# A change to a kernel

A Trainium2 kernel in raw Bass. Each change is traced through the code before it is run; then its result is given, and at the end why.

## The inputs

From the reference program:

~~~python
kernel_name = 'mk_macaron_d2_jaxref_r8_3252b5'
~~~

The reference program's inputs, by name, type and shape:

~~~text
L0_attn_x: float32 [16, 256, 128]
L0_attn_w_qkv: float32 [384, 128]
L0_attn_w_gated: float32 [128, 128]
L0_attn_w_proj: float32 [128, 128]
L0_attn_gn_weight: float32 [128]
L0_attn_gn_bias: float32 [128]
L0_ffn_rW1: float32 [128, 512]
L0_ffn_rb1: float32 [512]
L0_ffn_rW2: float32 [512, 512]
L0_ffn_rb2: float32 [512]
L0_ffn_rW3: float32 [512, 8]
L0_ffn_rb3: float32 [8]
L0_ffn_eW1: float32 [8, 128, 512]
L0_ffn_eb1: float32 [8, 512]
L0_ffn_eW2: float32 [8, 512, 128]
L0_ffn_eb2: float32 [8, 128]
L1_attn_w_qkv: float32 [384, 128]
L1_attn_w_proj: float32 [128, 128]
L1_attn_b_proj: float32 [128]
L1_ffn_wq: float32 [128, 128]
L1_ffn_wk: float32 [128, 128]
L1_ffn_wv: float32 [128, 128]
L1_ffn_wp: float32 [128, 128]
L1_ffn_wo: float32 [128, 128]
L1_ffn_ln1_g: float32 [128]
L1_ffn_ln1_b: float32 [128]
L1_ffn_ln2_g: float32 [128]
L1_ffn_ln2_b: float32 [128]
L1_ffn_sel_w: float32 [128, 32]
L1_ffn_keys: float32 [32, 128, 128]
L1_ffn_values: float32 [32, 128, 128]
~~~

## The kernel

This version passes the check below. Parts that the changes do not touch are left out, as marked.

~~~python
from contextlib import ExitStack
import numpy as np
import concourse.bass as bass
from concourse import mybir
F32 = mybir.dt.float32
BF16 = mybir.dt.bfloat16
U32 = mybir.dt.uint32
ALU = mybir.AluOpType
ACT = mybir.ActivationFunctionType
AX = mybir.AxisListType
P = 128
B, T, C = 16, 256, 128
TT = T // P
H, HD = 16, 8
QUAD = 4
E0, HID, CAP = 8, 512, 40
KH = HID // P
# ... lines 18 to 23 stand in the diff
class Ring:
    def __init__(self, psum, filled, emptied, per, banks):
# ... lines 26 to 28 left out
    def bank(self, item, k):
        return self.psum[:, (item[1] * self.per + k) % self.banks, :]
    def done(self, item, k):
        return self.nth(item, k) + self.banks
class Pool_:
# ... lines 34 to 40 left out
    def sb(self, name, shape, dt=F32):
        return self.ctx.enter_context(self.nc.sbuf_tensor(f"{self.tag}_{name}", shape, dt))
    def ps(self, name, shape, dt=F32):
        return self.ctx.enter_context(self.nc.psum_tensor(f"{self.tag}_{name}", shape, dt))
    def sem(self, name):
        self.sems.append(self.nc.alloc_semaphore(f"{self.tag}_{name}"))
        return self.sems[-1]
def steps(eng, first, last, step, lead=1, trail=1):
# ... lines 49 to 59 left out
def is_first(s, at=0):
# ... lines 61 to 63 left out
def before(item, n=1):
# ... lines 65 to 67 left out
def routed_ffn(nc, tag, x_sb, k, w):
    G, GT, NB = B // 2, 4, 2
    S = E0 * CAP
    SW, NW = 2 * CAP, E0 // 2
    W = GT * P
    x_g = x_sb[:, :, :].rearrange("p (g t) c -> p g t c", t=GT)
    with ExitStack() as ctx:
# ... lines 75 to 95 left out
        d = a.sb("d", [P, 2, GT * E0, CAP])
        g = a.sb("g", [P, 2, GT * E0, CAP])
# ... lines 98 to 114 stand in the diff
            if w.load is not None:
                w.load(sp)
        @block.tensor
        def _(pe):
# ... lines 119 to 233 left out
        def _(act):
# ... lines 235 to 246 left out
            def softmax_exp(it):
                act.wait_ge(lg_ready, it[0] + 1)
                nc.scalar.activation(ex[:, :, :], lg[:, :, :], ACT.Exp).then_inc(ex_ready, 1)
            def experts(it, routed):
                act.wait_ge(ea.filled, ea.nth(it, 0))
                nc.scalar.activation(xd[:, :, 0, :], ea.bank(it, 0)[:, 0:S].rearrange("p (e s) -> p e s", e=E0),
                                     ACT.Copy).then_inc(ea.emptied, 1)
                for e in range(0, E0, 2):
                    act.wait_ge(ea.filled, ea.nth(it, 1 + e // 2))
                    for j in range(KH):
                        last = nc.scalar.activation(hh[:, e, j, :], ea.bank(it, 1 + e // 2)[:, j * SW:(j + 1) * SW],
                                                    ACT.Relu, bias=w.eb1[:, e, j:j + 1])
                    last.then_inc(ea.emptied, 1)
                    if e == 2 and routed is not None:
                        softmax_exp(routed)
                act.wait_ge(ea.filled, ea.nth(it, 5))
                for e in range(4):
                    last = nc.scalar.activation(eot[:, :, e, :], ea.bank(it, 5)[:, e * P:e * P + SW]
                                                .rearrange("p (b s) -> p b s", b=NB), ACT.Identity,
# ... lines 266 to 276 stand in the diff
                if within(s, 0, G - 1):
                    route(it)
# ... lines 279 to 290 stand in the diff
                i = it[0]
                for t in range(GT):
# ... lines 293 to 310 left out
            def softmax_shift(it):
# ... lines 312 to 317 left out
                nc.vector.tensor_reduce(top[:, :], lg[:, :, :], AX.X, ALU.max).then_inc(top_ready, 1)
# ... lines 319 to 368 left out
            def hidden(it, e):
                dve.wait_ge(ev.filled, ev.nth(it, 1 + e // 2))
# ... lines 371 to 373 left out
                last.then_inc(ev.emptied, 1)
            def experts_first(it, routed):
                dve.wait_ge(ev.filled, ev.nth(it, 0))
                nc.vector.tensor_copy(xd[:, :, 1, :], ev.bank(it, 0)[:, 0:S].rearrange("p (e s) -> p e s", e=E0))\
                    .then_inc(ev.emptied, 1)
# ... lines 379 to 390 left out
            def experts_last(it):
                dve.wait_ge(ev.filled, ev.nth(it, 5))
                for e in range(4, E0):
                    last = nc.vector.tensor_scalar(eot[:, :, e, :], ev.bank(it, 5)[:, (e - 4) * P:(e - 4) * P + SW]
                                                   .rearrange("p (b s) -> p b s", b=NB), w.eb2[:, e:e + 1], None,
                                                   ALU.add)
# ... lines 397 to 407 stand in the diff
                xs = x_g[:, it[0], :, :].rearrange("p t c -> p (t c)")
                nc.vector.scalar_tensor_tensor(xs, ev.bank(it, 9), 0.5, xs, ALU.mult, ALU.add)\
                    .then_inc(ev.emptied, 1)
# ... lines 411 to 442 left out
        def _(pool):
            def ln_root(it):
                pool.wait_ge(ln_aggr, it[0] + 1)
                nc.gpsimd.tensor_tensor(veps[:, :], mv[:, :, 1], k.eps[:, 0:GT], ALU.add).then_inc(ln_veps, 1)
                pool.wait_ge(ln_veps, it[0] + 1)
                nc.gpsimd.tensor_tensor(rstd[:, :], veps[:, :], k.minus_half[:, 0:GT], ALU.pow).then_inc(ln_rstd, 1)
            def weigh(it):
                pool.wait_ge(d_ready, it[0] + 1)
                nc.gpsimd.tensor_tensor(g[:, it[1], :, :], d[:, it[1], :, :],
                                        sc[:, :, :].rearrange("p t e -> p (t e)").unsqueeze(2)
                                        .to_broadcast([P, GT * E0, CAP]), ALU.mult).then_inc(g_ready, 1)
            def step(it, inner=False):
                s = it[0]
                if is_first(s):
                    ln_root(it)
                if within(s, 0, G - 2):
                    ln_root(after(it))
                if within(s, 0, G - 1):
                    weigh(it)
            pool.wait_ge(k.loaded, k.loaded_count)
            steps(pool, 0, G - 1, step, lead=1, trail=1)
# ... lines 464 to 474 left out
        at = present.index(name)
# ... lines 476 to 478 left out
    def bank(self, it, name):
        return self.psum[:, self._place(it, name)[1] % self.banks, :]
    def done(self, it, name):
        return self.nth(it, name) + self.banks
class Pipeline:
# ... lines 484 to 497 left out
    def run(eng, step):
        steps(eng, 0, Pipeline.LAST, step, lead=3, trail=3)
def heads_of(v):
    def at(vm, par, t):
        whole = vm[:, par, t, :, :]
        return bass.AP(whole.tensor, whole.offset, [list(whole.ap[0]), [C + HD, QUAD], [QUAD * HD, H // QUAD], [1, HD]])
    return at(*v)
# ... lines 505 to 511 stand in the diff
            sp.wait_ge(stacked, i * STACKED)
            sp.sem_inc(passed, 1)
        sp.wait_ge(parts_ready, i + 1)
        sp.dma_start(scratch[par].rearrange("n c t -> c n t"), parts[:, par, :, :, :].rearrange("c n u t -> c (n u) t"))\
            .then_inc(bounced, 16)
        if not is_first(i) and not is_first(i, 1):
            sp.wait_ge(sr.filled, (i - 1) * H)
            sp.sem_inc(passed, 1)
        sp.wait_ge(bounced, i * 16 + 16)
        for first, run in RUNS:
            for dst, which, part, each in ((qs, 0, QSLOT[first], 0), (ks, 1, 0, 2 * P * T)):
# ... lines 523 to 528 stand in the diff
    x_b = x_sb[:, :, :].rearrange("p (b t) c -> p b t c", t=TT)
    AB = 4
    LAG = 2
    with ExitStack() as ctx:
        a = Pool_(nc, ctx, tag)
        w0, wp = a.sb("w0", [P, 6, C]), a.sb("wp", [P, C])
        rope, decay, group = a.sb("rope", [P, 4, T]), a.sb("decay", [P, H, T + P]), a.sb("group", [P, P])
# ... lines 536 to 538 left out
        xn = a.sb("xn", [P, TT, C])
        xt = a.sb("xt", [P, T])
# ... lines 541 to 547 stand in the diff
        gate, eg = a.sb("gate", [P, T]), a.sb("eg", [P, T])
        silu = a.sb("silu", [P, 2, T])
# ... lines 550 to 555 left out
        ob = a.sb("ob", [P, TT, C])
        y_ps = a.ps("y", [P, 2, 512])
        desk = Desk(a.ps("desk", [P, 2, 512]), a.sem("desk_filled"), a.sem("desk_emptied"),
                    [("gm", 3), ("v", 1), ("gv", 3), ("g", 1), ("o", 3), ("xt", 0), ("q", 0), ("k", 0)], 2)
# ... lines 560 to 570 stand in the diff
        def _(sp):
            for dst, src in ((w0[:, :, :], io["w0"].rearrange("p (n c) -> p n c", c=C)), (rope[:, :, :], io["rope"]),
# ... lines 573 to 579 stand in the diff
                pe.wait_ge(desk.emptied, desk.nth(it, name))
                return desk.bank(it, name)
            def attend_scores(it, n):
                h = (n % QUAD) * QUAD + n // QUAD
                pe.wait_ge(sr.emptied, sr.nth(it, n))
                out = sr.bank(it, n)
                nc.tensor.matmul(out[:, 0:T], ks[:, it[1], h, 0:P], qs[:, it[1], h, :], start=True, stop=True)
                nc.tensor.matmul(out[:, T:T + P], ks[:, it[1], h, P:T], qs[:, it[1], h, P:T], start=True,
                                 stop=True).then_inc(sr.filled, 1)
            def attend_values(it, n):
                r, j = n // QUAD, n % QUAD
                q = slice(j * QUAD * HD, (j + 1) * QUAD * HD)
                pe.wait_ge(sr.emptied, sr.done(it, n))
                nc.tensor.matmul(y_ps[q, it[1], 0:T], vm[:, it[1], 0, r, q], att[:, n % AB, 0:T],
                                 start=(r == 0), stop=False, skip_group_check=True)
                nc.tensor.matmul(y_ps[q, it[1], P:T], vm[:, it[1], 1, r, q], att[:, n % AB, T:T + P],
                                 start=False, stop=(r == QUAD - 1), skip_group_check=True).then_inc(av_done, 1)
# ... lines 597 to 655 left out
        def _(act):
            act.sem_inc(desk.emptied, 2)
            def taken(it, name):
                act.wait_ge(desk.filled, desk.nth(it, name))
                return desk.bank(it, name)
            def step(it, inner=False):
                new, prep, end = Pipeline.start(it), Pipeline.prepare(it), Pipeline.finish(it)
                if end:
                    bank = taken(it, "gm")
                    nc.scalar.activation(mean[:, :], bank[:, 0:1], ACT.Copy).then_inc(desk.emptied, 1)
                if prep:
                    bank = taken(it, "v")
                    for t in range(TT):
                        last = nc.scalar.activation(
                            heads_of((vm, prep[1], t)),
                            bank[:, t * P:(t + 1) * P].rearrange("p (j r d) -> p r j d", r=QUAD, d=HD), ACT.Copy)
                    last.then_inc(desk.emptied, 1)
                if end:
                    bank = taken(it, "gv")
                    nc.scalar.activation(var[:, :], bank[:, 0:1], ACT.Copy).then_inc(desk.emptied, 1)
                if prep:
                    bank = taken(it, "g")
                    if not is_first(prep[0]):
                        act.wait_ge(silu_ready, prep[0])
                    nc.scalar.activation(gate[:, :], bank[:, 0:T], ACT.Copy)
                    nc.scalar.activation(eg[:, :], bank[:, 0:T], ACT.Exp, scale=-1.0).then_inc(desk.emptied, 1)
                if end:
                    bank = taken(it, "o")
                    if not is_first(end[0]):
                        act.wait_ge(x_done, end[0])
                    nc.scalar.activation(ob[:, :, :].rearrange("p t c -> p (t c)"), bank[:, 0:T], ACT.Copy)\
                        .then_inc(desk.emptied, 1)
                if new:
                    bank = taken(it, "xt")
                    nc.scalar.activation(xt[:, :], bank[:, 0:T], ACT.Copy).then_inc(desk.emptied, 1)
                    for name, dst in (("q", qp), ("k", kp)):
                        bank = taken(it, name)
                        if not is_first(new[0]):
                            act.wait_ge(qk_ready, new[0] * 2)
                        nc.scalar.activation(dst[:, :, :].rearrange("p u t -> p (u t)"), bank, ACT.Copy)\
                            .then_inc(desk.emptied, 1)
            act.wait_ge(vm_zero, 1)
            Pipeline.run(act, step)
        @block.vector
        def _(dve):
            dve.sem_inc(sr.emptied, AB)
            nc.vector.memset(one[:, :], 1.0).then_inc(one_ready, 1)
            nc.vector.memset(vm[:, :, :, :, :].rearrange("p a b c d -> p (a b c d)"), 0.0).then_inc(vm_zero, 1)
            def turn(it, new, name):
                src, turned, u = (qp, qp_turned, 0) if name == "q" else (kp, kp_turned, 2)
                dve.wait_ge(desk.emptied, desk.done(it, name))
                nc.vector.tensor_tensor(src[:, :, :], src[:, :, :], rope[:, u:u + 2, :], ALU.mult).then_inc(turned, 1)
            def small(it, n):
                new, prep, end = Pipeline.start(it), Pipeline.prepare(it), Pipeline.finish(it)
                if end:
# ... lines 711 to 722 left out
                    if n == 7:
                        dve.wait_ge(y_rstd, b + 1)
                        nc.vector.tensor_tensor(ga[:, :], rstd_y[:, :], gnw[:, :], ALU.mult).then_inc(ga_ready, 1)
                        dve.wait_ge(ga_ready, b + 1)
                        nc.vector.scalar_tensor_tensor(nb[:, :], mean[:, :], ga[:, 0:1], gnb[:, :], ALU.mult,
                                                       ALU.subtract).then_inc(nb_ready, 1)
                        dve.wait_ge(nb_ready, b + 1)
                        nc.vector.tensor_scalar(yn[:, :], y_ps[:, par, 0:T], ga[:, 0:1], nb[:, 0:1], ALU.mult,
                                                ALU.subtract).then_inc(yn_ready, 1)
                        dve.wait_ge(yn_ready, b + 1)
# ... lines 733 to 767 left out
            def decayed(b, n):
                h = (n % QUAD) * QUAD + n // QUAD
                dve.wait_ge(sr.filled, sr.nth(b, n))
                if not (is_first(b[0]) and n < AB):
                    dve.wait_ge(av_done, b[0] * H + n - AB + 1)
                nc.vector.tensor_tensor(att[:, n % AB, :], sr.bank(b, n)[:, 0:T + P], decay[:, h, :], ALU.mult)\
                    .then_inc(sr.emptied, 1)
            def step(it, inner=False):
                b, end = Pipeline.attend(it), Pipeline.finish(it)
                if end:
                    dve.wait_ge(av_done, end[0] * H + H)
                for n in range(H):
# ... lines 780 to 782 left out
            dve.wait_ge(k.loaded, k.loaded_count)
            dve.wait_ge(loaded, LOADS)
# ... lines 785 to 790 stand in the diff
                    b, par = prep
                    pool.wait_ge(part1, b + 1)
                    nc.gpsimd.tensor_tensor(rest[:, :, :], qk[:, :, :], parts[:, par, 0, :, :], ALU.subtract)\
                        .then_inc(rest1, 1)
                    pool.wait_ge(part2, b + 1)
                    nc.gpsimd.tensor_tensor(parts[:, par, 2, :, :], rest[:, :, :], parts[:, par, 1, :, :],
                                            ALU.subtract).then_inc(parts_ready, 1)
                if end:
                    b = end[0]
                    pool.wait_ge(desk.emptied, desk.done(it, "gv"))
                    nc.gpsimd.tensor_tensor(veps_y[:, :], var[:, :], k.eps[:, 0:1], ALU.add).then_inc(y_veps, 1)
                    pool.wait_ge(y_veps, b + 1)
                    nc.gpsimd.tensor_tensor(rstd_y[:, :], veps_y[:, :], k.minus_half[:, 0:1], ALU.pow)\
                        .then_inc(y_rstd, 1)
# ... lines 805 to 815 left out
                if end:
                    b = end[0]
                    pool.wait_ge(desk.emptied, desk.done(it, "o"))
                    nc.gpsimd.tensor_tensor(x_b[:, b, :, :], x_b[:, b, :, :], ob[:, :, :], ALU.add).then_inc(x_done, 1)
                if prep:
                    b, par = prep
                    pool.wait_ge(eg2, b + 1)
                    if not is_first(b) and not is_first(b, 1):
                        pool.wait_ge(gated_ready, b - 1)
# ... lines 825 to 830 left out
            pool.wait_ge(k.loaded, k.loaded_count)
# ... lines 832 to 834 left out
    return (hs % QUAD) * QUAD + hs // QUAD
def layer1_weights(nc, a, io):
# ... lines 837 to 843 stand in the diff
    with ExitStack() as ctx:
# ... lines 845 to 852 stand in the diff
            sp.dma_start(wp[:, :, :], io["wp"]).then_inc(loaded, 16)
            sp.dma_start(w.selw[:, :], io["selw"]).then_inc(w.small_loaded, 16)
            sp.dma_start(w.ln[:, :], io["ln"]).then_inc(w.small_loaded, 16)
# ... lines 856 to 861 stand in the diff
                                 slots_of(scratch[u], run, 2 * P * C, C)).then_inc(stacked, 16)
            sp.dma_start(w.keys[:, :, :], io["keys"]).then_inc(w.experts_loaded, 16)
# ... lines 864 to 869 stand in the diff
            nc.vector.tensor_copy(parts[:, 0, :, :], wp[:, :, :]).then_inc(part1, 1)
            dve.wait_ge(part1, 1)
            nc.vector.tensor_tensor(rest[:, :, :], wp[:, :, :], parts[:, 0, :, :], ALU.subtract).then_inc(rest1, 1)
            dve.wait_ge(rest1, 1)
            nc.vector.tensor_copy(parts[:, 1, :, :], rest[:, :, :]).then_inc(part2, 1)
            dve.wait_ge(part2, 1)
            nc.vector.tensor_tensor(parts[:, 2, :, :], rest[:, :, :], parts[:, 1, :, :], ALU.subtract)\
                .then_inc(parts_ready, 1)
# ... lines 878 to 887 left out
def softmax_attention(nc, tag, x_sb, k, io, w=None, x2t_all=None, gates=None):
    rel = w is not None
    x_b = x_sb[:, :, :].rearrange("p (b t) c -> p b t c", t=TT)
    SB = 2 if rel else 4
    NR, RRS, AHEAD = 16, 8, 3
    with ExitStack() as ctx:
        a = Pool_(nc, ctx, tag)
        wq, wo = a.sb("wq", [P, 3, C]), a.sb("wo", [P, C])
        stats, mv = a.sb("stats", [P, TT, 6]), a.sb("mv", [P, TT, 2])
        veps, rstd = a.sb("veps", [P, TT]), a.sb("rstd", [P, TT])
# ... lines 898 to 904 stand in the diff
        zs = a.sb("zs", [P, 2, TT, H])
        pr = a.sb("pr", [P, 4, 2, T])
        pts = a.sb("pts", [P, 2, TT, QUAD, T])
        rz, rz8, rzb = a.sb("rz", [P, TT, H]), a.sb("rz8", [P, TT, H, HD]), a.sb("rzb", [P, T])
        yn, ob = a.sb("yn", [P, T]), a.sb("ob", [P, TT, C])
        if rel:
            src = a.sb("src", [P, B, TT, C])
            pe_t, turn = a.sb("pe", [P, T]), a.sb("turn", [P, 2, T])
            tmp, rr = a.sb("tmp", [P, 2, 2, T]), a.sb("rr", [P, RRS, T])
            s1, x2 = a.sb("s1", [P, TT, C]), a.sb("x2", [P, TT, C])
# ... lines 915 to 922 left out
        else:
            bp = a.sb("bp", [P, C])
        sr = Ring(a.ps("sr", [P, SB, 512]), a.sem("sr_filled"), a.sem("sr_emptied"), NR, SB)
        tr = [Ring(a.ps(f"tr{e}", [P, 1, 512]), a.sem(f"tr{e}_filled"), a.sem(f"tr{e}_emptied"), NR // 2, 1)
              for e in range(2)]
        y_ps = a.ps("y", [P, 512])
        desk = Desk(a.ps("desk", [P, 1, 512]), a.sem("desk_filled"), a.sem("desk_emptied"),
                    [("rz", 3), ("v", 1), ("o", 3)] + ([("x2t", 3), ("sel", 3)] if rel else []) +
                    [("xt", 0), ("qk", 0)], 1)
# ... lines 932 to 940 stand in the diff
                     "s1_rstd x2_ready gate_step gates_ready").split()
            (src_ready, src_stats, src_aggr, src_veps, src_rstd, turned, rr_ready, s1_ready, s1_stats, s1_aggr,
             s1_veps, s1_rstd, x2_ready, gate_step, gates_ready) = [a.sem(n) for n in names]
        block = ctx.enter_context(nc.Block())
# ... lines 945 to 955 left out
        LOADS = 16 * (4 if rel else 3)
        @block.sync
        def _(sp):
            sp.dma_start(wq[:, :, :], io["w4" if rel else "w5"].rearrange("p (n c) -> p n c", c=C)).then_inc(loaded, 16)
            sp.dma_start(wo[:, :], io["w4p" if rel else "w5p"]).then_inc(loaded, 16)
            if rel:
                sp.dma_start(pe_t[:, :], io["pe"]).then_inc(loaded, 16)
# ... lines 963 to 969 stand in the diff
                pe.wait_ge(desk.emptied, desk.nth(it, name))
                return desk.bank(it, name)
            def relate(b, hs):
                if hs == 0:
                    pe.wait_ge(stacked, b[0] * STACKED + STACKED)
# ... lines 975 to 977 left out
                for u in range(2):
                    mm = nc.tensor.matmul(out[:, u * T:(u + 1) * T], w.ws[:, u, h, :], qs[:, b[1], h, :],
                                          start=True, stop=True)
                mm.then_inc(ur.filled, 1)
            def scores(b, n):
                r, jj, t = n // QUAD, n // 2 % 2, n % 2
                pe.wait_ge(sr.emptied, sr.nth(b, n))
                if rel and t == 0:
                    pe.wait_ge(rr_ready, b[0] * H + n + 2)
                for x in range(2):
                    h = (2 * jj + x) * QUAD + r
                    out = sr.bank(b, n)[:, x * T:(x + 1) * T]
# ... lines 990 to 994 left out
                mm.then_inc(sr.filled, 1)
# ... lines 996 to 1005 left out
            def values(b, r):
                for e in range(2):
                    pe.wait_ge(tr[e].emptied, tr[e].done(b, 2 * r + 1))
                if r == 0 and later_than(b, 1):
                    pe.wait_ge(yn_ready, b[0])
# ... lines 1011 to 1016 left out
                mm.then_inc(av_done, 1)
            def small(it, n):
                b, e = new(it), finish(it)
                if n == 3 and e:
                    pe.wait_ge(rz8_ready, e[0] + 1)
# ... lines 1022 to 1032 left out
                if n == 6 and e:
                    out = fill(it, "o")
                    pe.wait_ge(yn_ready, e[0] + 1)
                    for t in range(TT):
# ... lines 1037 to 1061 stand in the diff
                    mm.then_inc(desk.filled, 1)
            def step(it, inner=False):
                for n in range(NR):
                    small(it, n)
                    if rel:
# ... lines 1067 to 1069 left out
                    if attend(it):
                        if n == 0 and not rel:
                            pe.wait_ge(stacked, attend(it)[0] * STACKED + STACKED)
# ... lines 1073 to 1080 left out
            pe.wait_ge(k.loaded, k.loaded_count)
            pe.wait_ge(loaded, LOADS)
# ... lines 1083 to 1085 left out
        def take_turned(eng, b, n, copy):
            r, jj, t = n // QUAD, n // 2 % 2, n % 2
            ring = tr[t]
            eng.wait_ge(ring.filled, ring.nth(b, n // 2))
# ... lines 1090 to 1094 left out
        def _(act):
# ... lines 1096 to 1103 left out
            def exponentials(b, n):
                t, hs = n % 2, n - n % 2
                act.wait_ge(nm_ready, b[0] * NR + n + 1)
                if n >= 4 or later_than(b, 1):
                    act.wait_ge(tr[t].filled, b[0] * (NR // 2) + n // 2 - 1)
                if n == 0 and later_than(b, 2):
                    act.wait_ge(rz_ready, b[0] - 1)
                for x in range(2):
                    h = head_at(hs + x)
                    last = nc.scalar.activation(pr[:, n % 4, x, :], sr.bank(b, n)[:, x * T:(x + 1) * T], ACT.Exp,
                                                bias=nm[:, n % SB, x:x + 1], accum_out=zs[:, b[1], t, h:h + 1])
                last.then_inc(sr.emptied, 1)
            def small(it, n):
# ... lines 1117 to 1120 left out
                if n == 4 and p:
                    bank = taken(it, "v")
                    if not is_first(p[0]) and not is_first(p[0], 1):
                        act.wait_ge(av_done, (p[0] - 1) * QUAD)
                    for t in range(TT):
                        last = copy(heads_of((vm, p[1], t)),
                                    bank[:, t * P:(t + 1) * P].rearrange("p (j r d) -> p r j d", r=QUAD, d=HD))
                    last.then_inc(desk.emptied, 1)
                if n == 6 and e:
                    bank = taken(it, "o")
# ... lines 1131 to 1149 stand in the diff
                                                    bias=w.ln[:, 1:2])
# ... lines 1151 to 1157 stand in the diff
                    copy(qk[:, :, :].rearrange("p u t -> p (u t)"), bank).then_inc(desk.emptied, 1)
            def step(it, inner=False):
# ... lines 1160 to 1167 left out
            if rel:
                act.wait_ge(w.small_loaded, w.small_count)
            Pipeline.run(act, step)
        @block.vector
        def _(dve):
            dve.sem_inc(tr[0].emptied, 1)
            if rel:
                dve.sem_inc(ur.emptied, 2)
            nc.vector.memset(vm[:, :, :, :, :].rearrange("p a b c d -> p (a b c d)"), 0.0).then_inc(vm_zero, 1)
            def measure(i, value, stats_, mv_, stats_sem, aggr_sem):
                for t in range(TT):
                    nc.vector.bn_stats(stats_[:, t, :], value(t)).then_inc(stats_sem, 1)
                dve.wait_ge(stats_sem, i * TT + TT)
                nc.vector.memset(k.idle, 0.0)
# ... lines 1182 to 1188 left out
            def maxima(b, n):
                dve.wait_ge(sr.filled, sr.nth(b, n))
                nc.vector.tensor_reduce(nm[:, n % SB, :], sr.bank(b, n).rearrange("p (x s) -> p x s", x=2), AX.X,
                                        ALU.max, negate=True).then_inc(nm_ready, 1)
            def rotate(b, hs):
                dve.wait_ge(ur.filled, ur.nth(b, hs))
                if hs >= 2 or later_than(b, 1):
                    dve.wait_ge(rr_ready, b[0] * H + hs - 1)
# ... lines 1197 to 1231 left out
            def small(it, n):
                b, p, e = new(it), prep(it), finish(it)
                if e:
                    i, par = e
                    if n == 1:
                        dve.wait_ge(sr.emptied, sr.done(e, NR - 1))
                        nc.vector.reciprocal(rz[:, :, :], zs[:, par, :, :]).then_inc(rz_ready, 1)
                        dve.wait_ge(rz_ready, i + 1)
                        nc.vector.tensor_copy(rz8[:, :, :, :], rz[:, :, :].unsqueeze(3).to_broadcast([P, TT, H, HD]))\
                            .then_inc(rz8_ready, 1)
                    if n == 4:
                        dve.wait_ge(av_done, (i + 1) * QUAD)
                        dve.wait_ge(desk.emptied, desk.done(it, "rz"))
                        nc.vector.tensor_tensor(yn[:, :], y_ps[:, 0:T], rzb[:, :], ALU.mult).then_inc(yn_ready, 1)
                    if rel and n == 7:
# ... lines 1247 to 1251 left out
                                                       ALU.mult, ALU.add)
                        measure(i, lambda t: s1[:, t, :], stats3, mv3, s1_stats, s1_aggr)
# ... lines 1254 to 1260 stand in the diff
                    if n == 1:
                        if not is_first(i) and not is_first(i, 1):
                            dve.wait_ge(bounced, i * 16 - 16)
                        dve.wait_ge(desk.emptied, desk.done(before(it), "qk"))
                        nc.vector.tensor_copy(parts[:, par, 0, :, :], qk[:, :, :]).then_inc(part1, 1)
                    if n == 3:
                        dve.wait_ge(rest1, i + 1)
                        nc.vector.tensor_copy(parts[:, par, 1, :, :], rest[:, :, :]).then_inc(part2, 1)
                if b:
                    i = b[0]
                    x_of = lambda t: x_b[:, i, t, :]
                    if rel and n == 5:
                        measure(i, x_of, stats2, mv2, src_stats, src_aggr)
                    if rel and n == 6:
# ... lines 1275 to 1280 left out
                    if n == 11:
                        dve.wait_ge(ln_rstd, i + 1)
                        normalise(lambda t: xn[:, t, :], (lambda t: src[:, i, t, :]) if rel else x_of, mv, rstd, xn_ready)
            def step(it, inner=False):
                for n in range(NR):
                    if rel:
# ... lines 1287 to 1295 left out
            dve.wait_ge(k.loaded, k.loaded_count)
            dve.wait_ge(loaded, LOADS)
            nc.vector.tensor_scalar(wq[:, 0, :], wq[:, 0, :], float(np.float32(HD ** -0.5)), None, ALU.mult)\
                .then_inc(wq_scaled, 1)
# ... lines 1300 to 1305 stand in the diff
                pool.wait_ge(veps_sem, i + 1)
                nc.gpsimd.tensor_tensor(rstd_[:, :], veps_[:, :], k.minus_half[:, 0:TT], ALU.pow).then_inc(rstd_sem, 1)
            def add_forms(b, hs):
                if hs % 2 == 0 and (hs >= RRS or later_than(b, 1)):
                    pool.wait_ge(sr.filled, b[0] * NR + hs + 2 - RRS)
# ... lines 1311 to 1313 left out
            def small(it, n):
                b, p, e = new(it), prep(it), finish(it)
                if p:
                    i, par = p
                    if n == 1:
                        pool.wait_ge(part1, i + 1)
                        nc.gpsimd.tensor_tensor(rest[:, :, :], qk[:, :, :], parts[:, par, 0, :, :], ALU.subtract)\
                            .then_inc(rest1, 1)
                    if n == 3:
                        pool.wait_ge(part2, i + 1)
                        nc.gpsimd.tensor_tensor(parts[:, par, 2, :, :], rest[:, :, :], parts[:, par, 1, :, :],
                                                ALU.subtract).then_inc(parts_ready, 1)
                if e:
# ... lines 1327 to 1329 left out
                    if not rel and n == 7:
                        pool.wait_ge(desk.emptied, desk.done(it, "o"))
                        nc.gpsimd.tensor_tensor(ob[:, :, :], ob[:, :, :], bp[:, :].unsqueeze(1)
                                                .to_broadcast([P, TT, C]), ALU.add).then_inc(bias_added, 1)
# ... lines 1334 to 1351 left out
def mixture(nc, tag, x_sb, k, w, x2t, gates):
    G, GT = 8, 4
    HB, OB = 4, 4
    LAG = 2
    with ExitStack() as ctx:
# ... lines 1357 to 1363 left out
        block = ctx.enter_context(nc.Block())
# ... lines 1365 to 1368 left out
        def _(pe):
            def hidden(it, e):
                pe.wait_ge(hr.emptied, hr.nth(it, e))
                nc.tensor.matmul(hr.bank(it, e), w.keys[:, e, :], x2_g[:, it[0], :], start=True, stop=True)\
                    .then_inc(hr.filled, 1)
            def output(it, e):
                pe.wait_ge(our.emptied, our.nth(it, e))
                pe.wait_ge(hr.emptied, hr.done(it, e))
                for t in range(GT):
                    mm = nc.tensor.matmul(our.bank(it, e)[:, t * P:(t + 1) * P], ht[:, e % HB, t * P:(t + 1) * P],
                                          w.values[:, e, :], start=True, stop=True)
                mm.then_inc(our.filled, 1)
            pe.wait_ge(w.experts_loaded, w.experts_count)
            with pe.Fori(0, G) as g:
                it = (g, 0)
                for e in range(E1 + LAG):
                    if e < E1:
                        hidden(it, e)
                    if e >= LAG:
                        output(it, e - LAG)
        @block.scalar
        def _(act):
            act.sem_inc(hr.emptied, HB)
            with act.Fori(0, G) as g:
                it = (g, 0)
                for e in range(E1):
                    act.wait_ge(hr.filled, hr.nth(it, e))
                    nc.scalar.activation(ht[:, e % HB, :], hr.bank(it, e), ACT.Relu).then_inc(hr.emptied, 1)
        @block.vector
        def _(dve):
            dve.sem_inc(our.emptied, OB)
            with dve.Fori(0, G) as g:
                it = (g, 0)
                nc.vector.tensor_copy(gg[:, :, :], gates_g[:, g, :, :]).then_inc(gg_ready, 1)
                dve.wait_ge(gg_ready, g + 1)
                for e in range(E1):
                    dve.wait_ge(our.filled, our.nth(it, e))
                    for t in range(GT):
                        out = our.bank(it, e)[:, t * P:(t + 1) * P]
                        if e == 0:
                            last = nc.vector.tensor_scalar(acc[:, t, :], out, gg[:, t, e:e + 1], None, ALU.mult)
                        else:
                            if t == 0:
                                dve.wait_ge(our.emptied, our.done(it, e - 1))
                            last = nc.vector.scalar_tensor_tensor(acc[:, t, :], out, gg[:, t, e:e + 1], acc[:, t, :],
                                                                  ALU.mult, ALU.add)
                    last.then_inc(our.emptied, 1)
                dve.wait_ge(our.emptied, our.done(it, E1 - 1))
                nc.vector.scalar_tensor_tensor(x_g[:, g, :, :], acc[:, :, :], 0.5, x_g[:, g, :, :], ALU.mult, ALU.add)
# ... lines 1418 to 1434 left out
    k.loaded, k.loaded_count = a.sem("loaded"), 5
    return k
def load_x(nc, k, x, x_sb):
    with ExitStack() as ctx:
        a = Pool_(nc, ctx, "load")
        x_in, table_in = a.sem("x_in"), a.sem("table_in")
        block = ctx.enter_context(nc.Block())
        @block.sync
        def _(sp):
            sp.dma_start(k.table[:, :], k.source).then_inc(table_in, 16)
            sp.dma_start(x_sb[:, :, :], x.rearrange("b (t p) c -> p (b t) c", p=P)).then_inc(x_in, 16)
            sp.wait_ge(x_in, 16)
        @block.vector
        def _(dve):
            nc.vector.memset(k.ones_bf, 1.0).then_inc(k.loaded, 1)
            nc.vector.memset(k.eps, EPS).then_inc(k.loaded, 1)
            nc.vector.memset(k.minus_half, -0.5).then_inc(k.loaded, 1)
            dve.wait_ge(table_in, 16)
            nc.vector.tensor_copy(k.tri_bf, k.table[:, P:2 * P]).then_inc(k.loaded, 1)
            dve.sem_inc(k.loaded, 1)
def store_x(nc, x_sb, out):
    with ExitStack() as ctx:
        a = Pool_(nc, ctx, "store")
        stored = a.sem("stored")
        block = ctx.enter_context(nc.Block())
        @block.sync
        def _(sp):
            sp.dma_start(out.rearrange("b (t p) c -> p (b t) c", p=P), x_sb[:, :, :]).then_inc(stored, 16)
            sp.wait_ge(stored, 16)
# ... lines 1464 to 1568 left out
~~~

## The check

Each version is built for the chip and then run in the instruction-level simulator with its race detector on. The run must end, and the outputs must be finite and agree with the reference within bounds. A version can fail by a data race, a semaphore race, a deadlock, NaN or inf, wrong values, a read of memory that it has not written, or a refusal by the build. The simulator fills memory that was never written with NaN and refuses most reads of bytes that still belong to an earlier tile.

## Change 1, to the kernel above

~~~diff
--- before.py
+++ after.py
@@ -18,6 +18,7 @@
 E1, TOPK = 32, 4
 EPS = 1e-5
 SLOTS = 6
+ROWS = 96
 QSLOT = (0, 0, 0, 1, 1, 2)
 KSLOT = (0, 1, 2, 0, 1, 0)
 RUNS = ((0, 3), (3, 2), (5, 1))
@@ -98,17 +99,17 @@
         xd = a.sb("xd", [P, E0, NB, CAP])
         hh = a.sb("hh", [P, E0, KH, NB * CAP])
         eot = a.sb("eot", [P, NB, E0, CAP])
-        eos = a.sb("eos", [SW, NB, NW, C])
-        gts = a.sb("gts", [SW, GT, NW, P])
+        eos = a.sb("eos", [ROWS, NB, NW, C])
+        gts = a.sb("gts", [ROWS, GT, NW, P])
         ra = Ring(a.ps("ra", [P, 2, 512]), a.sem("ra_filled"), a.sem("ra_emptied"), 5, 2)
         rv = Ring(a.ps("rv", [P, 2, 512]), a.sem("rv_filled"), a.sem("rv_emptied"), 6, 2)
         ea = Ring(a.ps("ea", [P, 2, 512]), a.sem("ea_filled"), a.sem("ea_emptied"), 9, 2)
         ev = Ring(a.ps("ev", [P, 2, 512]), a.sem("ev_filled"), a.sem("ev_emptied"), 10, 2)
         ln_stats, ln_aggr, ln_veps, ln_rstd, xn_ready = [a.sem(n) for n in (
             "ln_stats", "ln_aggr", "ln_veps", "ln_rstd", "xn_ready")]
-        top_ready, lg_ready, ex_ready, den_step, sc_ready, best_step, bestf, mask_step, off_ready, d_ready, g_ready = [
+        top_ready, lg_ready, ex_ready, den_step, sc_ready, best_step, bestf, mask_step, off_ready, d_ready, g_ready, padded = [
             a.sem(n) for n in ("top_ready", "lg_ready", "ex_ready", "den_step", "sc_ready", "best_step", "bestf",
-                               "mask_step", "off_ready", "d_ready", "g_ready")]
+                               "mask_step", "off_ready", "d_ready", "g_ready", "padded")]
         block = ctx.enter_context(nc.Block())
         @block.sync
         def _(sp):
@@ -266,11 +267,11 @@
                                                 bias=w.eb2[:, e:e + 1])
                 last.then_inc(ea.emptied, 1)
                 act.wait_ge(ea.filled, ea.nth(it, 6))
-                nc.scalar.activation(eos[:, 0, :, :].rearrange("p v c -> p (v c)"), ea.bank(it, 6)[0:SW, :],
+                nc.scalar.activation(eos[0:SW, 0, :, :].rearrange("p v c -> p (v c)"), ea.bank(it, 6)[0:SW, :],
                                      ACT.Copy).then_inc(ea.emptied, 1)
                 for t in (0, 2):
                     act.wait_ge(ea.filled, ea.nth(it, 7 + t // 2))
-                    nc.scalar.activation(gts[:, t, :, :].rearrange("p v c -> p (v c)"),
+                    nc.scalar.activation(gts[0:SW, t, :, :].rearrange("p v c -> p (v c)"),
                                          ea.bank(it, 7 + t // 2)[0:SW, :], ACT.Copy).then_inc(ea.emptied, 1)
             def step(it, inner=False):
                 s = it[0]
@@ -279,12 +280,15 @@
                     if is_first(s):
                         softmax_exp(it)
                 if is_first(s):
+                    act.wait_ge(padded, 2)
                     act.wait_ge(w.experts_loaded, w.experts_count)
                 if within(s, 1, G):
                     experts(before(it), it if within(s, 0, G - 1) else None)
             steps(act, 0, G, step, lead=1, trail=2)
         @block.vector
         def _(dve):
+            nc.vector.memset(eos[64:ROWS, :, :, :].rearrange("p b v c -> p (b v c)"), 0.0).then_inc(padded, 1)
+            nc.vector.memset(gts[64:ROWS, :, :, :].rearrange("p t v c -> p (t v c)"), 0.0).then_inc(padded, 1)
             dve.sem_inc(rv.emptied, rv.banks)
             dve.sem_inc(ev.emptied, ev.banks)
             def ln_measure(it):
@@ -397,11 +401,11 @@
                 last.then_inc(ev.emptied, 1)
             def combine(it):
                 dve.wait_ge(ev.filled, ev.nth(it, 6))
-                nc.vector.tensor_copy(eos[:, 1, :, :].rearrange("p v c -> p (v c)"), ev.bank(it, 6)[0:SW, :])\
+                nc.vector.tensor_copy(eos[0:SW, 1, :, :].rearrange("p v c -> p (v c)"), ev.bank(it, 6)[0:SW, :])\
                     .then_inc(ev.emptied, 1)
                 for t in (1, 3):
                     dve.wait_ge(ev.filled, ev.nth(it, 7 + t // 2))
-                    nc.vector.tensor_copy(gts[:, t, :, :].rearrange("p v c -> p (v c)"),
+                    nc.vector.tensor_copy(gts[0:SW, t, :, :].rearrange("p v c -> p (v c)"),
                                           ev.bank(it, 7 + t // 2)[0:SW, :]).then_inc(ev.emptied, 1)
             def residual(it):
                 dve.wait_ge(ev.filled, ev.nth(it, 9))
@@ -505,7 +509,11 @@
 STACKED = 16 * 2 * len(RUNS)
 def slots_of(part, run, each, n):
     return bass.AP(part.tensor, part.offset, [[each, run], [H * n, HD], [1, H * n]])
-def stack_parts(sp, parts, scratch, qs, ks, parts_ready, bounced, stacked, passed, sr):
+def pad_rows(eng, qs, ks, padded):
+    for tile in (qs, ks):
+        for rows in (slice(32, 64), slice(64, ROWS)):
+            eng.memset(tile[rows, :, :, :].rearrange("p a h t -> p (a h t)"), 0.0).then_inc(padded, 1)
+def stack_parts(sp, parts, scratch, qs, ks, parts_ready, bounced, stacked, passed, sr, padded):
     def step(it, inner=False):
         i, par = it
         if not is_first(i):
@@ -523,6 +531,7 @@
                 slots = slots_of(scratch[par, 2 * part + which], run, each, T)
                 sp.dma_start(dst[first * HD:(first + run) * HD, par, :, :].rearrange("s h t -> s (h t)"), slots)\
                     .then_inc(stacked, 16)
+    sp.wait_ge(padded, 4)
     steps(sp, 0, B - 1, step, lead=2, trail=2)
     sp.wait_ge(stacked, B * STACKED)
 def retention(nc, tag, x_sb, k, io):
@@ -541,7 +550,7 @@
         qp, kp = a.sb("qp", [P, 2, T]), a.sb("kp", [P, 2, T])
         qk, rest = a.sb("qk", [P, 2, T]), a.sb("rest", [P, 2, T])
         parts = a.sb("parts", [P, 2, 3, 2, T], BF16)
-        qs, ks = a.sb("qs", [SLOTS * HD, 2, H, T], BF16), a.sb("ks", [SLOTS * HD, 2, H, T], BF16)
+        qs, ks = a.sb("qs", [ROWS, 2, H, T], BF16), a.sb("ks", [ROWS, 2, H, T], BF16)
         scratch = nc.dram_tensor(f"{tag}_scratch", (2, 6, P, T), BF16, kind="Internal").ap()
         vm = a.sb("vm", [P, 2, TT, QUAD, C])
         one = a.sb("one", [P, 1])
@@ -560,11 +569,11 @@
         sr = Ring(a.ps("sr", [P, AB, 512]), a.sem("sr_filled"), a.sem("sr_emptied"), H, AB)
         (loaded, vm_zero, ln_stats, ln_aggr, ln_veps, ln_rstd, xn_ready, qp_turned, kp_turned, qk_ready, part1, rest1,
          part2, parts_ready, bounced, stacked, eg1, eg2, one_ready, silu_ready, av_done, y_stats, y_aggr, dm_ready, qv_ready,
-         y_veps, y_rstd, ga_ready, nb_ready, yn_ready, gated_ready, x_done, passed) = [a.sem(n) for n in (
+         y_veps, y_rstd, ga_ready, nb_ready, yn_ready, gated_ready, x_done, passed, padded) = [a.sem(n) for n in (
              "loaded", "vm_zero", "ln_stats", "ln_aggr", "ln_veps", "ln_rstd", "xn_ready", "qp_turned", "kp_turned",
              "qk_ready", "part1", "rest1", "part2", "parts_ready", "bounced", "stacked", "eg1", "eg2", "one_ready", "silu_ready",
              "av_done", "y_stats", "y_aggr", "dm_ready", "qv_ready", "y_veps", "y_rstd", "ga_ready", "nb_ready",
-             "yn_ready", "gated_ready", "x_done", "passed")]
+             "yn_ready", "gated_ready", "x_done", "passed", "padded")]
         LOADS = 16 * 7
         block = ctx.enter_context(nc.Block())
         @block.sync
@@ -573,7 +582,7 @@
                              (decay[:, :, :], io["decay"]), (group[:, :], io["group"]), (gnw[:, :], io["gnw"]),
                              (gnb[:, :], io["gnb"]), (wp[:, :], io["w0p"])):
                 sp.dma_start(dst, src).then_inc(loaded, 16)
-            stack_parts(sp, parts, scratch, qs, ks, parts_ready, bounced, stacked, passed, sr)
+            stack_parts(sp, parts, scratch, qs, ks, parts_ready, bounced, stacked, passed, sr, padded)
         @block.tensor
         def _(pe):
             def fill(it, name):
@@ -785,6 +794,7 @@
             Pipeline.run(dve, step)
         @block.gpsimd
         def _(pool):
+            pad_rows(nc.gpsimd, qs, ks, padded)
             def step(it, inner=False):
                 new, prep, end = Pipeline.start(it), Pipeline.prepare(it), Pipeline.finish(it)
                 if prep:
@@ -837,7 +847,7 @@
     w = Weights()
     w.keys, w.values = a.sb("keys", [P, E1, P]), a.sb("values", [P, E1, C])
     w.selw, w.ln = a.sb("selw", [P, E1]), a.sb("ln", [P, 4])
-    w.ws = a.sb("ws", [SLOTS * HD, 2, H, C], BF16)
+    w.ws = a.sb("ws", [ROWS, 2, H, C], BF16)
     w.experts_loaded, w.experts_count = a.sem("experts_loaded"), 32
     w.small_loaded, w.small_count = a.sem("small_loaded"), 32
     scratch = nc.dram_tensor("l1_scratch", (6, P, C), BF16, kind="Internal").ap()
@@ -845,8 +855,8 @@
         b = Pool_(nc, ctx, "wp")
         wp, rest = b.sb("wp", [P, 2, C]), b.sb("rest", [P, 2, C])
         parts = b.sb("parts", [P, 3, 2, C], BF16)
-        loaded, part1, rest1, part2, parts_ready, bounced, stacked = [b.sem(n) for n in (
-            "loaded", "part1", "rest1", "part2", "parts_ready", "bounced", "stacked")]
+        loaded, part1, rest1, part2, parts_ready, bounced, stacked, padded = [b.sem(n) for n in (
+            "loaded", "part1", "rest1", "part2", "parts_ready", "bounced", "stacked", "padded")]
         block = ctx.enter_context(nc.Block())
         @block.sync
         def _(sp):
@@ -856,6 +866,7 @@
             sp.wait_ge(parts_ready, 1)
             sp.dma_start(scratch.rearrange("n c f -> c n f"), parts[:, :, :, :].rearrange("c n u f -> c (n u) f")).then_inc(bounced, 16)
             sp.wait_ge(bounced, 16)
+            sp.wait_ge(padded, 2)
             for first, run in RUNS:
                 for u in range(2):
                     sp.dma_start(w.ws[first * HD:(first + run) * HD, u, :, :].rearrange("s h f -> s (h f)"),
@@ -864,6 +875,10 @@
             sp.dma_start(w.values[:, :, :], io["values"]).then_inc(w.experts_loaded, 16)
             sp.wait_ge(w.small_loaded, w.small_count)
             sp.wait_ge(stacked, STACKED)
+        @block.gpsimd
+        def _(pool):
+            for rows in (slice(32, 64), slice(64, ROWS)):
+                nc.gpsimd.memset(w.ws[rows, :, :, :].rearrange("p u h f -> p (u h f)"), 0.0).then_inc(padded, 1)
         @block.vector
         def _(dve):
             dve.wait_ge(loaded, 16)
@@ -898,7 +913,7 @@
         xn, xt = a.sb("xn", [P, TT, C]), a.sb("xt", [P, T])
         qk, rest = a.sb("qk", [P, 2, T]), a.sb("rest", [P, 2, T])
         parts = a.sb("parts", [P, 2, 3, 2, T], BF16)
-        qs, ks = a.sb("qs", [SLOTS * HD, 2, H, T], BF16), a.sb("ks", [SLOTS * HD, 2, H, T], BF16)
+        qs, ks = a.sb("qs", [ROWS, 2, H, T], BF16), a.sb("ks", [ROWS, 2, H, T], BF16)
         scratch = nc.dram_tensor(f"{tag}_scratch", (2, 6, P, T), BF16, kind="Internal").ap()
         vm = a.sb("vm", [P, 2, TT, QUAD, C])
         nm = a.sb("nm", [P, SB, 2])
@@ -932,9 +947,9 @@
         if rel:
             ur = Ring(a.ps("ur", [P, 2, 512]), a.sem("ur_filled"), a.sem("ur_emptied"), H, 2)
         names = ("loaded wq_scaled vm_zero ln_stats ln_aggr ln_veps ln_rstd xn_ready part1 rest1 part2 parts_ready "
-                 "bounced stacked passed nm_ready av_done rz_ready rz8_ready yn_ready bias_added x_done").split()
+                 "bounced stacked passed padded nm_ready av_done rz_ready rz8_ready yn_ready bias_added x_done").split()
         (loaded, wq_scaled, vm_zero, ln_stats, ln_aggr, ln_veps, ln_rstd, xn_ready, part1, rest1, part2, parts_ready,
-         bounced, stacked, passed, nm_ready, av_done, rz_ready, rz8_ready, yn_ready, bias_added, x_done) = [
+         bounced, stacked, passed, padded, nm_ready, av_done, rz_ready, rz8_ready, yn_ready, bias_added, x_done) = [
              a.sem(n) for n in names]
         if rel:
             names = ("src_ready src_stats src_aggr src_veps src_rstd turned rr_ready s1_ready s1_stats s1_aggr s1_veps "
@@ -963,7 +978,7 @@
                 sp.dma_start(turn[:, :, :], io["turn"]).then_inc(loaded, 16)
             else:
                 sp.dma_start(bp[:, :], io["b5p"].partition_broadcast(P)).then_inc(loaded, 16)
-            stack_parts(sp, parts, scratch, qs, ks, parts_ready, bounced, stacked, passed, sr)
+            stack_parts(sp, parts, scratch, qs, ks, parts_ready, bounced, stacked, passed, sr, padded)
         @block.tensor
         def _(pe):
             def fill(it, name):
@@ -1037,25 +1052,25 @@
                         mm = nc.tensor.matmul(out[:, t * P:(t + 1) * P], yn[:, t * P:(t + 1) * P], wo[:, :],
                                               start=True, stop=True)
                     mm.then_inc(desk.filled, 1)
-                if rel and n == 9 and e:
+                if rel and n == 10 and e:
                     out = fill(it, "x2t")
                     pe.wait_ge(x2_ready, e[0] * TT + TT)
                     for t in range(TT):
                         mm = nc.tensor.transpose(out[:, t * P:(t + 1) * P], x2[:, t, :], k.ident)
                     mm.then_inc(desk.filled, 1)
-                if rel and n == 11 and e:
+                if rel and n == 12 and e:
                     out = fill(it, "sel")
                     for t in range(TT):
                         mm = nc.tensor.matmul(out[:, t * E1:(t + 1) * E1], x2s[:, t * P:(t + 1) * P], w.selw[:, :],
                                               start=True, stop=True)
                     mm.then_inc(desk.filled, 1)
-                if n == 12 and b:
+                if n == 13 and b:
                     pe.wait_ge(xn_ready, b[0] * TT + TT)
                     out = fill(it, "xt")
                     for t in range(TT):
                         mm = nc.tensor.transpose(out[:, t * P:(t + 1) * P], xn[:, t, :], k.ident)
                     mm.then_inc(desk.filled, 1)
-                if n == 13 and b:
+                if n == 14 and b:
                     out = fill(it, "qk")
                     for u in range(2):
                         mm = nc.tensor.matmul(out[:, u * T:(u + 1) * T], wq[:, u, :], xt[:, :], start=True, stop=True)
@@ -1131,19 +1146,19 @@
                     if not is_first(e[0]):
                         act.wait_ge(s1_ready if rel else x_done, e[0])
                     copy(ob[:, :, :].rearrange("p t c -> p (t c)"), bank[:, 0:T]).then_inc(desk.emptied, 1)
-                if rel and n == 9 and e:
+                if rel and n == 10 and e:
                     bank = taken(it, "x2t")
                     nc.scalar.activation(x2s[:, :], bank[:, 0:T], ACT.Identity, scale=w.ln[:, 2:3], bias=w.ln[:, 3:4])
                     tiles = x2t_all[:, :, :].rearrange("p (b t) c -> p b (t c)", t=TT)
                     nc.scalar.activation(tiles[:, e[0], :], bank[:, 0:T], ACT.Identity, scale=w.ln[:, 2:3],
                                          bias=w.ln[:, 3:4]).then_inc(desk.emptied, 1)
-                if rel and n == 11 and e:
+                if rel and n == 12 and e:
                     bank = taken(it, "sel")
                     if not is_first(e[0]):
                         act.wait_ge(gates_ready, e[0])
                     nc.scalar.activation(sel[:, :, :].rearrange("p t e -> p (t e)"), bank[:, 0:TT * E1], ACT.Exp,
                                          scale=-1.0).then_inc(desk.emptied, 1)
-                if n == 12 and b:
+                if n == 13 and b:
                     bank = taken(it, "xt")
                     if rel:
                         last = nc.scalar.activation(xt[:, :], bank[:, 0:T], ACT.Identity, scale=w.ln[:, 0:1],
@@ -1151,7 +1166,7 @@
                     else:
                         last = copy(xt[:, :], bank[:, 0:T])
                     last.then_inc(desk.emptied, 1)
-                if n == 13 and b:
+                if n == 14 and b:
                     bank = taken(it, "qk")
                     if not is_first(b[0]):
                         act.wait_ge(rest1, b[0])
@@ -1254,7 +1269,7 @@
                     if rel and n == 8:
                         dve.wait_ge(s1_rstd, i + 1)
                         normalise(lambda t: x2[:, t, :], lambda t: s1[:, t, :], mv3, rstd3, x2_ready)
-                    if rel and n == 13:
+                    if rel and n == 14:
                         gate(it)
                 if p:
                     i, par = p
@@ -1300,6 +1315,7 @@
             Pipeline.run(dve, step)
         @block.gpsimd
         def _(pool):
+            pad_rows(nc.gpsimd, qs, ks, padded)
             def root(i, mv_, veps_, rstd_, aggr_sem, veps_sem, rstd_sem):
                 pool.wait_ge(aggr_sem, i + 1)
                 nc.gpsimd.tensor_tensor(veps_[:, :], mv_[:, :, 1], k.eps[:, 0:TT], ALU.add).then_inc(veps_sem, 1)
~~~

### Trace

1. The hunks, in order.
- `ROWS = 96` is added.
- `routed_ffn`: `eos` and `gts` grow from `SW` = 80 to 96 partitions; new semaphore `padded`.
- ScalarE and VectorE copies write `eos[0:SW]` and `gts[0:SW]`.
- ScalarE waits `padded` ≥ 2; VectorE opens with two memsets over `64:ROWS`.
- `pad_rows` is new; `stack_parts` waits `padded` ≥ 4.
- `retention`, `softmax_attention`: `qs`, `ks` grow from 48 to 96 partitions; GpSimd calls `pad_rows`.
- `layer1_weights`: `w.ws` grows to 96; a new GpSimd section has two memsets; SP waits `padded` ≥ 2.
- `softmax_attention`: desk items move from `n` = 9, 11, 12, 13 to 10, 12, 13, 14 on TensorE and ScalarE; `gate` moves from 13 to 14 on VectorE.

2. Space and shapes. Only partition counts grow. Bytes per partition stay: `qs` is 2·16·256·2 = 16 KiB both ways, `eos` 2·4·128·4 = 4 KiB, `gts` 8 KiB. Each pool gains one semaphore. The printed matmuls take `ks[:, it[1], h, 0:P]` with `qs[:, it[1], h, :]`, and `w.ws[:, u, h, :]` with `qs[:, b[1], h, :]`; both sides now hold 96 rows from partition 0, within the 128-row array. The matmuls that read `eos` and `gts` are left out.

3. Operand legality. The memsets start at partitions 32 (32 rows) and 64 (32 rows), so each covers exactly one quadrant. All targets are SBUF, which GpSimd may write. The rearrange `"p a h t -> p (a h t)"` merges contiguous dims into 8192 bf16 elements with unit step; `w.ws` gives 4096. Nothing here breaks a shape or memory rule.

4. Coverage of `qs` and `ks`. `RUNS` = (0,3), (3,2), (5,1) with `HD` = 8 makes DMAs write rows 0:24, 24:40, 40:48 for parity `par`. The memsets write rows 32:96 for both parities. The union is 0:96, so no unwritten row is read. Rows 48:96 are zero on both operands and add 0 to each score. Rows 32:48 are written twice: is the order fixed? `pad_rows` increments `padded` once for each of 2 tiles × 2 slices = 4, and `sp.wait_ge(padded, 4)` stands before `steps(sp, ...)`, which issues every stacking DMA. A value of 4 needs all four memsets complete. TensorE reads after `pe.wait_ge(stacked, ...)` in `softmax_attention`, so the chain is memset, `padded`, SP, DMA, `stacked`, matmul. The matching wait in `retention` is left out and unchanged. `pad_rows` is GpSimd's first work and waits on nothing, so SP cannot stall for ever there.

5. `w.ws`. DMAs cover 0:48, memsets 32:96. `sp.wait_ge(padded, 2)` precedes the stacking loop and matches the two increments. The GpSimd section has no waits. The readers in `relate` belong to a later block; before this block ends SP has awaited the memsets at `sp.wait_ge(padded, 2)` and the stacking DMAs at `sp.wait_ge(stacked, STACKED)`. This access is ordered.

6. `eos` and `gts`, ScalarE side. Memsets cover 64:96 and copies cover 0:80, so 64:80 overlaps. ScalarE writes `eos[0:SW, 0]` and `gts[0:SW, t]` for t = 0, 2 inside `experts`, first at s = 1. `act.wait_ge(padded, 2)` runs at s = 0 under `is_first(s)`, earlier in its stream, and 2 is the full count. TensorE's read of rows 80:96 follows ScalarE's copies through `ea.emptied`, if the left-out matmuls keep their waits on it; they need those for rows 0:80 already.

7. `eos` and `gts`, VectorE side. `combine` writes `eos[0:SW, 1]` and `gts[0:SW, 1 or 3]`, rows 64:80 of which VectorE's own memsets wrote. VectorE has no `wait_ge(padded, ...)`. The Trainium skill, "VectorE: DVE Perf Modes", warns that consecutive instructions on this engine are not fenced by program order alone. Does a semaphore chain close the write-after-write? The first `combine` waits `ev.filled` ≥ `ev.nth(it, 6)`. Item 6 of `ev` holds turned `eot` data; `eot[:, :, e, :]` for e < 4 is written by ScalarE in `experts`, after its `padded` wait. TensorE's producer of item 6 is left out, so the exact wait is unseen. A second route is partly printed: the memsets are VectorE's first instructions, and a later VectorE increment, `lg_ready`, feeds ScalarE, whose `ex_ready` returns before any `combine`. The Trainium skill, "PSUM — Partial Sum Buffer", states that VectorE's queue is strict FIFO. The two writes lie a whole routing trip apart, with waits between, and this suspicion does not grow into a shown race.

8. The new neighbours on VectorE. After the memsets come `dve.sem_inc(rv.emptied, rv.banks)` and `dve.sem_inc(ev.emptied, ev.banks)`. These release PSUM banks and say nothing about `eos`; firing before the memsets finish changes no dependency.

9. The shifted desk items. The desk order is rz, v, o, x2t, sel, xt, qk with one bank. TensorE and ScalarE both now take o at 6, x2t at 10, sel at 12, xt at 13, qk at 14. The sequence is unchanged and all values are below `NR` = 16, so every `desk.nth` count per trip is the same. For trips with only `b` (the first), xt and qk run at 13 and 14; for trips with only `e` (the last), x2t and sel run at 10 and 12.

10. Deadlock from the shift? Each producer against its consumer:
- `x2_ready` comes from VectorE at n = 8; TensorE waits at 10.
- `xn_ready` comes at n = 11; TensorE waits at 13.
- `sel` is written by ScalarE at 12; `gate` runs at 14, still two slots later. Its body is left out.
- `gates_ready` ≥ `e[0]` at ScalarE n = 12 refers to the previous trip's `gate`.
- `rest1` ≥ `b[0]` at ScalarE n = 14 comes from GpSimd at n = 1 of the same trip.
- `desk.done(before(it), "qk")` at VectorE n = 1 refers to the previous trip's n = 14.
- The next trip's "rz" at n = 3 needs qk emptied, done one trip earlier.
Every producer in this list still sits at a smaller slot than its consumer, or in the previous trip. Waits on VectorE and GpSimd that kept their `n` refer to rz, o or the previous trip's qk; rz and o did not move. The score rings are interleaved with these slots by left-out lines, and the moved items only come later relative to them.

11. Data hazards from the shift. `xt` is read by qk of the previous trip before the desk hands over the bank for the new xt. `xn` is rewritten at n = 11 of the next trip and `x2` at n = 8; their reads at 13 and 10 precede qk at 14, whose emptying VectorE awaits at n = 1 in trips with `p`. In the last trips without `p`, VectorE's `desk.done(it, "rz")` at n = 4 gives the same order, since rz follows all earlier desk items.

12. Weighing. No printed line shows a certain fault. Coverage is complete, each `padded` count matches its increments, and the shifts keep the order. The riskiest new access is the overlap on rows 32:48 of `qs` and `ks`, closed by `sp.wait_ge(padded, 4)`; next is VectorE's rewrite of `eos[64:80]` and `gts[64:80]`, ordered only through indirect chains. A race there or a build refusal stays possible, but the forecast is a pass.

Verdict before the run: it passes the check (chance of passing: 77 in 100).

### Result

The version failed with a data race.

~~~text
RaceCondition: Serialization hazard (Pool instruction with Q7 core 0 writing SBUF partitions 32-47 then Pool instruction with Q7 core 2 writing SBUF partitions 32-47): the earlier instruction is Pool instruction #32 and engine Pool is only synchronized with Pool instructions through #29 when the current instruction issues; two Q7 cores both reading, or both writing, the same 16 SBUF partitions at the same time can corrupt data and hang the Pool engine (seen on trn2 hardware). Make the Pool engine wait for the earlier instruction's completion before it issues the current one.
Earlier instruction:
I-3916 :  PL Memset out=[dt.bfloat16@r2_ks_set+262144:[[8192, 32], [1, 8192]]] mode=Const constant=0  update:S[r2_padded]++1
Current instruction:
I-3921 :  PL TensorTensor wait:S[r2_ln_aggr]>=1 out=[dt.float32@r2_veps_set:[[2, 128], [1, 2]]] in=[dt.float32@r2_mv_set+1:[[4, 128], [2, 2]], dt.float32@all_half_set:[[16, 128], [1, 2]]] op=AluOpType.add  update:S[r2_ln_veps]++1
~~~

## Trying a fix

The earlier instruction is the `ks` memset from `pad_rows`: offset 262144 = 32·8192, so it starts at partition 32. Q7 cores count from that start, so core 0 writes rows 32-47. The current one, `veps_` in `root` or its likely twin in `retention`, starts at partition 0, so core 2 writes rows 32-47. It waits only for `ln_aggr` ≥ 1, which does not cover memset #32; Pool knows completion only through #29. The new `pad_rows` call set this off: SP waits for `padded`, Pool never does. The Trainium skill, "GPSIMD Engine Reference", says consecutive Pool instructions form no barrier between cores. Pool must wait for all 2·2 = 4 memsets before its full-width work, in both callers. The two `w.ws` memsets lack the same wait, so `layer1_weights` gets one for 2.

~~~diff
--- before.py
+++ after.py
@@ -796,4 +796,5 @@
         def _(pool):
             pad_rows(nc.gpsimd, qs, ks, padded)
+            pool.wait_ge(padded, 4)
             def step(it, inner=False):
                 new, prep, end = Pipeline.start(it), Pipeline.prepare(it), Pipeline.finish(it)
@@ -880,4 +881,5 @@
             for rows in (slice(32, 64), slice(64, ROWS)):
                 nc.gpsimd.memset(w.ws[rows, :, :, :].rearrange("p u h f -> p (u h f)"), 0.0).then_inc(padded, 1)
+            pool.wait_ge(padded, 2)
         @block.vector
         def _(dve):
@@ -1317,4 +1319,5 @@
         def _(pool):
             pad_rows(nc.gpsimd, qs, ks, padded)
+            pool.wait_ge(padded, 4)
             def root(i, mv_, veps_, rstd_, aggr_sem, veps_sem, rstd_sem):
                 pool.wait_ge(aggr_sem, i + 1)
~~~

Each wait asks for exactly the increments already issued on Pool, 4 or 2, so every memset is complete before a full-width Pool instruction issues, and no wait can stall for ever. Among themselves the memsets keep one core per group of 16 partitions: starts 32 and 64 never overlap. SP's waits stay valid. Left over are faults this one may have hidden, in the moved desk slots. A pass is likelier. Chance of passing: 83 in 100.

The patched version passed the check.

The pass confirms that making Pool wait on `padded` clears the reported hazard; the patched version was not run on a chip. The waits on 4 cure it and give up only the overlap of the memsets with Pool's later work. "lack the same wait" is true of `w.ws`, yet the printed GpSimd section there has no later instruction and the failed run, which may have stopped before that block, reported nothing of it, so that second hunk is a precaution.

## Why change 1 failed

The deciding rule is in the message: two Q7 cores must not both read, or both write, the same 16 SBUF partitions at once, even where the two tiles share no bytes. Before the change, the printed GpSimd compute instructions all started at partition 0, so a group of 16 partitions always fell to the same core. The message reports corruption and hangs on trn2; this kernel on a chip is not run.

The trace in hindsight. Step 4 stopped short. It closed with "`pad_rows` is GpSimd's first work and waits on nothing, so SP cannot stall for ever there", tracing only the chain from memset to SP to TensorE. It did not visit GpSimd's own next instructions, as step 8 did for VectorE. Step 3 checked the operands of each memset alone, and those are legal; it did not ask which Q7 core takes which partitions. Step 12 then held the overlap on rows 32:48 to be the riskiest new access and forecast a pass; that overlap was ordered. Its "No printed line shows a certain fault" was false: `pad_rows` and the full-width instruction in `root` are both printed, with no wait between them that covers the memsets.

The counts in steps 3 and 4 hold: 8192 elements, `padded` at 4, rows 0:48 and 32:96. The VectorE rewrite of `eos` and `gts`, which step 7 suspected, is unchanged in the patched version and raised nothing in the simulator.

To carry over. When a change adds GpSimd compute instructions over a partition slice whose start differs from that of their neighbours on GpSimd, find the groups of 16 partitions that two different cores both read or both write, even in different tiles. Check that GpSimd waits for the earlier instruction's completion, directly or through a chain of semaphores, or has an explicit drain between, before it issues the later one. A wait on that semaphore by another engine does not by itself order the Q7 cores.
